# A change to a kernel

A Trainium2 kernel in raw Bass. Each change is traced through the code before it is run; then its result is given, and at the end why.

## The inputs

From the reference program:

~~~python
kernel_name = 'mk_xattn_seq_d4_seqx_r2_4af5ff'
~~~

The reference program's inputs, by name, type and shape:

~~~text
x: float32 [2, 2048, 512]
ctx_2048: float32 [2, 77, 1024]
mask_S_fk1: float32 [2048]
mask_S_fk0: float32 [2048]
L0_xattn_Wq: float32 [512, 1024]
L0_xattn_Wk: float32 [1024, 1024]
L0_xattn_Wv: float32 [1024, 1024]
L0_xattn_Wo: float32 [1024, 512]
L0_xattn_bo: float32 [512]
L0_xattn_token_indices_A: int32 [2]
L0_xattn_token_indices_B: int32 [2]
L1_xattn_wq: float32 [512, 512]
L1_xattn_wk: float32 [1024, 128]
L1_xattn_wv: float32 [1024, 128]
L1_xattn_wo: float32 [512, 512]
L1_xattn_norm_w: float32 [512]
L2_xattn_Wq: float32 [512, 1024]
L2_xattn_Wk: float32 [1024, 1024]
L2_xattn_Wv: float32 [1024, 1024]
L2_xattn_Wo: float32 [1024, 512]
L2_xattn_bo: float32 [512]
L2_xattn_token_indices_A: int32 [2]
L2_xattn_token_indices_B: int32 [2]
L3_xattn_wq: float32 [512, 512]
L3_xattn_wk: float32 [1024, 128]
L3_xattn_wv: float32 [1024, 128]
L3_xattn_wo: float32 [512, 512]
L3_xattn_norm_w: float32 [512]
~~~

## The kernel

This version passes the check below. Parts that the changes do not touch are left out, as marked.

~~~python
from contextlib import ExitStack
import numpy as np
import concourse.bass as bass
from concourse import mybir
ALU = mybir.AluOpType
ACT = mybir.ActivationFunctionType
X = mybir.AxisListType.X
F32 = mybir.dt.float32
F32R = mybir.dt.float32r
I32 = mybir.dt.int32
P = 128
ROUNDS = 2
BATCH, ROWS, C = 2, 2048, 512
TOK, CTX = 77, 1024
HEADS = 16
DENSE_D, GROUP_D, KV_HEADS = 64, 32, 4
INNER = HEADS * DENSE_D
KEYS = HEADS * TOK
TILES = ROWS // P
CT, XT = C // P, CTX // P
# ... lines 21 to 39 left out
GROUP_CHUNKS = [range(g * 4 * TOK // P, ((g + 1) * 4 * TOK - 1) // P + 1) for g in range(KV_HEADS)]
FIRST_SLOT = [sum(len(x) for x in GROUP_CHUNKS[:g]) for g in range(KV_HEADS + 1)]
SLOTS = FIRST_SLOT[KV_HEADS]
def window_start(p):
    return p * 2 * TOK // P * P
WINDOW_AT = [0]
for _p in range(PAIRS):
    WINDOW_AT.append(WINDOW_AT[-1] + (-(-(_p + 1) * 2 * TOK // P)) * P - window_start(_p))
def build(nc, x, ctx_t, mask_a, mask_b, d_wq_t, d_wk, d_wv, d_wo, d_bo, d_idx,
          g_wq, g_wk, g_wv, g_wo, g_norm, ident_c, half_c, quarter_c, member_c, select_c, spread_c, token_c, out):
    ctx = ExitStack()
    with ctx:
        def sem(name):
            return ctx.enter_context(nc.semaphore(name))
# ... lines 54 to 59 left out
        select = sb("select", [TOK, TOK + P], F32R)
        spread = sb("spread", [P, KV_HEADS * P], F32R)
        norm_sb = sb("norm_sb", [P, CT])
        ctx_sb = sb("ctx_sb", [P, XT, BATCH * TOK])
        x_ring = sb("x_ring", [P, TILES, C])
        wst = [sb("wst0", [P, XT, C])]
        with ExitStack() as s:
            wst.append(sb("wst1", [P, XT, C], F32, s))
# ... lines 68 to 70 left out
        sb("wst1_place", [P, XT, C])
        small = sb("small", [P, 88])
        banks = ctx.enter_context(nc.psum_tensor("banks", [P, 8, BANK], F32))
# ... lines 74 to 78 left out
        with ExitStack() as s:
# ... lines 80 to 83 left out
            gk = sb("gk", [P, KV_HEADS, 2, BATCH, 4 * TOK], F32R, s)
            gv = sb("gv", [P, BATCH, SLOTS, 2, P], F32R, s)
        with ExitStack() as s:
            select_raw = sb("select_raw", [TOK, TOK + P], F32, s)
            spread_raw = sb("spread_raw", [P, KV_HEADS * P], F32, s)
# ... lines 89 to 123 left out
        with ExitStack() as s:
            sb("gxt_place", [P, 2 * CT * 2 * P], F32, s)
            k1 = sb("k1", [P, 2, BATCH * TOK], F32R, s)
            v1 = sb("v1", [P, BATCH, 2, P], F32R, s)
# ... lines 128 to 131 left out
        g_sum = [small[:, 16:32], small[:, 0:16]]
        g_rcp_of = [small[:, 32:48], small[:, 56:72]]
        g_row_max = small[:, 72:88]
        ssq = small[:, 48:50]
        rms = small[:, 50:52]
        mean_sq = small[:, 52:54]
        exponent = small[:, 54:56]
        x_mid = nc.dram_tensor("x_mid", [BATCH, TILES, P, C], F32, kind="Internal").ap()
        const_in = sem("const_in")
        passed = sem("passed")
        stage_done = sem("stage_done")
        x_there = sem("x_there")
        x_in = [sem(f"x_in{i}") for i in range(TILES)]
        x_out = [sem(f"x_out{i}") for i in range(TILES)]
# ... lines 146 to 151 stand in the diff
        kbd_ready, vbd_ready, zero_done = sem("kbd_ready"), sem("vbd_ready"), sem("zero_done")
        kt_raw, kt_hi_made, kt_lo_made = sem("kt_raw"), sem("kt_hi_made"), sem("kt_lo_made")
        vt_raw, vt_hi_made, vt_lo_made = sem("vt_raw"), sem("vt_hi_made"), sem("vt_lo_made")
        bias_link = sem("bias_link")
        d_xt_raw, d_xt_hi, d_xt_lo = sem("d_xt_raw"), sem("d_xt_hi"), sem("d_xt_lo")
        d_scores, d_biased, d_max = sem("d_scores"), sem("d_biased"), sem("d_max")
        d_shifted, d_exp, d_sum, d_rcp = sem("d_shifted"), sem("d_exp"), sem("d_sum"), sem("d_rcp")
        d_probs, d_bo_added = sem("d_probs"), sem("d_bo_added")
        d_pt_raw, d_pt_hi, d_pt_lo = sem("d_pt_raw"), sem("d_pt_hi"), sem("d_pt_lo")
        d_out = sem("d_out")
        consts_raw = sem("consts_raw")
        g_proj, kv_hi, kv_lo = sem("g_proj"), sem("kv_hi"), sem("kv_lo")
        k_spread, k_built = sem("k_spread"), sem("k_built")
        v_spread, v_built = sem("v_spread"), sem("v_built")
        wq_hi, wq_lo, wo_hi, wo_lo = sem("wq_hi"), sem("wq_lo"), sem("wo_hi"), sem("wo_lo")
        exponent_set = sem("exponent_set")
        g_sq, g_var, g_rms, g_xn = sem("g_sq"), sem("g_var"), sem("g_rms"), sem("g_xn")
        g_xt_raw, g_xt_hi, g_xt_lo = sem("g_xt_raw"), sem("g_xt_hi"), sem("g_xt_lo")
        g_q, g_qt_hi, g_qt_lo = sem("g_q"), sem("g_qt_hi"), sem("g_qt_lo")
        g_scores, g_max, g_shifted, g_exp = sem("g_scores"), sem("g_max"), sem("g_shifted"), sem("g_exp")
        g_sum_done, g_rcp, g_probs = sem("g_sum_done"), sem("g_rcp"), sem("g_probs")
        g_pt_raw, g_pt_hi, g_pt_lo = sem("g_pt_raw"), sem("g_pt_hi"), sem("g_pt_lo")
        g_o, g_ot_hi, g_ot_lo = sem("g_o"), sem("g_ot_hi"), sem("g_ot_lo")
        g_out = sem("g_out")
        STAGES = 2
        def stage_end(eng, rnd, n):
            eng.drain().then_inc(stage_done, 1)
            eng.wait_ge(stage_done, 4 * STAGES * rnd + 4 * (n + 1))
            eng.sem_inc(passed, 1)
        def sweep(eng, first, last, loops, step):
            i = first
            for lo, hi in loops:
                while i < lo:
                    step(i, i)
                    i += 1
                with eng.Fori(0, (hi - lo) // UNROLL) as j:
                    for u in range(UNROLL):
                        step(UNROLL * j + (lo + u), lo + u)
                i = hi
            while i <= last:
                step(i, i)
                i += 1
        def there(i, d, lo=0, n=TILES):
            return not isinstance(i, int) or lo <= i + d < n
        def duo(m, d):
            return there(m, d, 0, ALL_DUOS)
        def product(pe, dst, pairs, first=True, last=True, check=True):
            n = 3 * len(pairs)
            at = 0
            for (a_hi, a_lo), (b_hi, b_lo) in pairs:
                for a, b in ((a_hi, b_hi), (a_hi, b_lo), (a_lo, b_hi)):
                    mm = pe.matmul(dst, a, b, start=first and at == 0, stop=last and at == n - 1,
                                   skip_group_check=not check)
                    at += 1
            return mm
        GROUPS = [(ct, h0, nh) for ct in range(CT) for h0, nh in S_BANKS]
        KT_BANKS = (0, 1, 2, 6)
        VT_BANKS = (3, 4, 5)
        HALF = len(GROUPS) // 2
        def key_table_pe(pe, visit, numbers):
            for n in numbers:
                ct, h0, nh = GROUPS[n]
                if n >= len(KT_BANKS):
                    pe.wait_ge(kt_lo_made, visit * len(GROUPS) + n - len(KT_BANKS) + 1)
                for p in range(h0 // 2, (h0 + nh) // 2):
                    at = (p - h0 // 2) * 2 * TOK
                    mm = pe.matmul(banks[:, KT_BANKS[n % 4], at:at + 2 * TOK], wst[0][:, p, ct * P:(ct + 1) * P],
                                   k_bd[:, p, :], start=True, stop=True)
                mm.then_inc(kt_raw, 1)
        def value_table_pe(pe, visit):
            pe.wait_ge(vbd_ready, visit + 1)
            for c in range(CHUNKS):
                if c >= len(VT_BANKS):
                    pe.wait_ge(vt_lo_made, visit * CHUNKS + c - len(VT_BANKS) + 1)
                for p in pairs_of(c):
                    at = WINDOW_AT[p] + c * P - window_start(p)
# ... lines 228 to 233 stand in the diff
            def turn_x(i, u):
                pe.wait_ge(xs_ready, g0 + i + 1)
                for ct in range(CT):
                    mm = pe.transpose(banks[:, 6, ct * P:(ct + 1) * P], xs[:, u % 2, ct * P:(ct + 1) * P], ident[:, :])
                mm.then_inc(d_xt_raw, 1)
            def step(i, u):
                g = g0 + i
                if there(i, -2):
                    if isinstance(i, int) and i == 2:
                        pe.wait_ge(vt_lo_made, CHUNKS * (visit + 1))
                    pe.wait_ge(d_probs, g - 1)
                    for k, (c0, ncs) in enumerate(T_BANKS):
                        if there(i, -3):
                            pe.wait_ge(d_pt_lo, 3 * g - 8 + k)
                        for c in range(c0, c0 + ncs):
                            mm = pe.transpose(banks[0:rows_of(c), 3 + k, (c - c0) * P:(c - c0 + 1) * P],
                                              probs[:, u % 2, c * P:c * P + rows_of(c)], ident[:, :])
                        mm.then_inc(d_pt_raw, 1)
                if isinstance(i, int) and i == TILES and b < BATCH - 1:
                    pe.wait_ge(kbd_ready, visit + 2)
                    pe.wait_ge(d_biased, 3 * (g0 + TILES))
# ... lines 255 to 260 stand in the diff
                        if there(i, -1):
                            pe.wait_ge(d_biased, 3 * g - 2 + k)
                        cols = slice(h0 * TOK, (h0 + nh) * TOK)
                        product(pe, banks[:, k, 0:nh * TOK],
                                [((xt_hi[:, u % 2, ct, :], xt_lo[:, u % 2, ct, :]), (kt_hi[:, ct, cols], kt_lo[:, ct, cols]))
                                 for ct in range(CT)]).then_inc(d_scores, 1)
                if there(i, 1, 1):
                    turn_x(i + 1, u + 1)
                if there(i, -2):
                    if there(i, -3) or b:
                        pe.wait_ge(x_updated, a0 + i - 2)
                    for c in range(CHUNKS):
                        if c % 4 == 0:
                            pe.wait_ge(d_pt_lo, 3 * g - 5 + c // 4)
                        r = rows_of(c)
                        mm = product(pe, banks[:, 7, :], [((pt_hi[0:r, c, :], pt_lo[0:r, c, :]), (vt_hi[0:r, c, :], vt_lo[0:r, c, :]))],
# ... lines 277 to 328 stand in the diff
                d = d0 + m
                for k, (h0, nh) in enumerate(S_BANKS):
                    if side == 0 and duo(m, -1):
                        pe.wait_ge(g_shifted, 6 * d - 2 + k)
                    if side == 1:
                        pe.wait_ge(g_shifted, 6 * d + 1 + k)
                    for grp in range(h0 // 4, -(-(h0 + nh) // 4)):
                        lo, hi = max(h0, 4 * grp), min(h0 + nh, 4 * grp + 4)
                        cols = slice((lo - 4 * grp) * TOK, (hi - 4 * grp) * TOK)
                        own = slice(side * P, (side + 1) * P)
                        mm = product(pe, banks[:, k, (lo - h0) * TOK:(hi - h0) * TOK],
                                     [((qt_hi[:, u % 2, grp, own], qt_lo[:, u % 2, grp, own]),
                                       (gk[:, grp, 0, u // DUOS, cols], gk[:, grp, 1, u // DUOS, cols]))])
                    mm.then_inc(g_scores, 1)
            def turn_probs(t, side, before):
                pe.wait_ge(g_probs, t + 1)
                for k, (c0, ncs) in enumerate(T_BANKS):
                    if before:
                        pe.wait_ge(g_pt_lo, 3 * t - 2 + k)
                    for c in range(c0, c0 + ncs):
                        mm = pe.transpose(banks[0:rows_of(c), 3 + k, (c - c0) * P:(c - c0 + 1) * P],
                                          g_pr[:, side, c * P:c * P + rows_of(c)], ident[:, :])
                    mm.then_inc(g_pt_raw, 1)
            def step(m, u):
                d = d0 + m
                if duo(m, 0):
                    pe.wait_ge(g_qt_lo, 2 * d + 2)
                    if isinstance(m, int) and m == 0:
                        pe.wait_ge(k_built, KV_HEADS * (rnd + 1))
# ... lines 358 to 370 stand in the diff
                        mm = product(pe, banks[:, 6 + g // 2, g % 2 * 2 * P:(g % 2 + 1) * 2 * P],
                                     [((gq_hi[:, ct, g * P:(g + 1) * P], gq_lo[:, ct, g * P:(g + 1) * P]),
# ... lines 373 to 380 stand in the diff
                    pe.wait_ge(g_pt_lo, 6 * d)
                    for g in range(KV_HEADS):
                        if g % 2 == 0:
                            if duo(m, 1):
                                pe.wait_ge(g_qt_lo, 2 * d + 3 + g // 2)
                            elif duo(m, -2):
                                pe.wait_ge(x_updated, a0 + 2 * m - 3 + g // 2)
                        mm = product(pe, banks[:, 6 + g // 2, g % 2 * 2 * P:(g % 2 + 1) * 2 * P],
                                     [((gv[0:rows_of(c), (u - 1) // DUOS, FIRST_SLOT[g] + n, 0, :],
                                         gv[0:rows_of(c), (u - 1) // DUOS, FIRST_SLOT[g] + n, 1, :]),
                                       (gpt_hi[0:rows_of(c), c, :], gpt_lo[0:rows_of(c), c, :]))
                                      for n, c in enumerate(GROUP_CHUNKS[g])])
                        if g % 2:
                            mm.then_inc(g_o, 1)
                if isinstance(m, int) and m == 0:
                    pe.wait_ge(v_built, BATCH * V_LOADS * (rnd + 1))
                if duo(m, 0):
                    turn_probs(2 * d, 0, duo(m, -1))
                if duo(m, 2):
                    pe.wait_ge(g_xn, d + 3)
                    if duo(m, 0):
                        pe.wait_ge(g_shifted, 6 * d + 5)
                    for side in range(2):
                        for ct in range(CT):
                            mm = pe.transpose(banks[:, side, ct * P:(ct + 1) * P], xn[:, side, ct * P:(ct + 1) * P], ident[:, :])
                        mm.then_inc(g_xt_raw, 1)
                if duo(m, -1):
                    if isinstance(m, int) and m == 1:
                        pe.wait_ge(wo_lo, rnd + 1)
                    pe.wait_ge(g_ot_lo, 2 * d)
                    for side in range(2):
# ... lines 412 to 429 stand in the diff
                             (bo_sb, d_bo[bass.ds(rnd, 1)].rearrange("r p n -> p (r n)"))):
                act.dma_start(dst[:, :], src).then_inc(aux_in, 16)
            for n in range(4):
                for t in range(4 * n, 4 * n + 4):
                    act.wait_ge(proj_done, 16 * rnd + t + 1)
                    act.activation((k_t if t < PAIRS else v_t)[:, t % PAIRS, :], banks[:, t % 8, 0:BATCH * TOK],
                                   ACT.Copy).then_inc(proj_read, 1)
                act.dma_start(wst[n % 2][:, :, :], parts[n + 2]).then_inc(w_in[n % 2], 16)
        def key_table_act(act, visit, numbers):
            for n in numbers:
                ct, h0, nh = GROUPS[n]
                act.wait_ge(kt_raw, visit * len(GROUPS) + n + 1)
                act.activation(kt_hi[:, ct, h0 * TOK:(h0 + nh) * TOK], banks[:, KT_BANKS[n % 4], 0:nh * TOK],
                               ACT.Copy).then_inc(kt_hi_made, 1)
        def dense_act(act, rnd, b):
            visit = rnd * BATCH + b
            g0 = visit * TILES
            def xt_part(i, u):
                act.wait_ge(d_xt_raw, g0 + i + 1)
                if there(i, -2):
                    act.wait_ge(d_scores, 3 * (g0 + i) - 3)
                act.activation(xt_hi[:, u % 2, :, :].rearrange("p t n -> p (t n)"), banks[:, 6, :],
                               ACT.Copy).then_inc(d_xt_hi, 1)
            def step(i, u):
                g = g0 + i
# ... lines 455 to 460 left out
                if isinstance(i, int) and i == TILES and b < BATCH - 1:
                    key_table_act(act, visit + 1, range(HALF))
                if isinstance(i, int) and i == TILES + 1 and b < BATCH - 1:
# ... lines 464 to 472 left out
            for c in range(CHUNKS):
                r = rows_of(c)
                act.wait_ge(vt_raw, visit * CHUNKS + c + 1)
                act.activation(vt_hi[0:r, c, :], banks[0:r, VT_BANKS[c % 3], :], ACT.Copy).then_inc(vt_hi_made, 1)
            sweep(act, 0, TILES + 1, [TILE_LOOP], step)
        def copy_probs(act, k, bank, dst):
            c0, ncs = T_BANKS[k]
            full = ncs if rows_of(c0 + ncs - 1) == P else ncs - 1
            ins = act.activation(dst[:, c0:c0 + full, :], banks[:, bank, 0:full * P].rearrange("p (c n) -> p c n", n=P), ACT.Copy)
            if full < ncs:
                c, r = c0 + full, rows_of(c0 + full)
                ins = act.activation(dst[0:r, c, :], banks[0:r, bank, full * P:ncs * P], ACT.Copy)
            return ins
        def rest_of_probs(dve, k, bank, hi, lo):
            c0, ncs = T_BANKS[k]
            full = ncs if rows_of(c0 + ncs - 1) == P else ncs - 1
            at = slice(c0, c0 + full)
            ins = dve.tensor_tensor(lo[:, at, :], banks[:, bank, 0:full * P].rearrange("p (c n) -> p c n", n=P),
                                    hi[:, at, :].bitcast(F32), ALU.subtract)
            if full < ncs:
                c, r = c0 + full, rows_of(c0 + full)
                ins = dve.tensor_tensor(lo[0:r, c, :], banks[0:r, bank, full * P:ncs * P],
# ... lines 495 to 498 left out
        def ring(m, u, k):
            return slot((2 * m + k) % TILES if isinstance(m, int) else 2 * m + (k - TILES * (u // DUOS)))
        def group_act(act, rnd, x0):
# ... lines 502 to 509 left out
            def step(m, u):
# ... lines 511 to 515 left out
                if duo(m, 1):
                    for half_of in range(2):
                        act.wait_ge(g_q, 2 * d + 3 + half_of)
                        act.activation(qt_hi[:, (u + 1) % 2, 2 * half_of:2 * half_of + 2, :],
                                       banks[:, 6 + half_of, :].rearrange("p (g n) -> p g n", g=2), ACT.Copy).then_inc(g_qt_hi, 1)
                for half_of in range(2):
                    if duo(m, -1):
                        act.wait_ge(g_o, 2 * d - 1 + half_of)
                        act.activation(ot_hi[:, 2 * half_of:2 * half_of + 2, :],
                                       banks[:, 6 + half_of, :].rearrange("p (g n) -> p g n", g=2), ACT.Copy).then_inc(g_ot_hi, 1)
# ... lines 526 to 537 left out
                if duo(m, 2):
                    for side in range(2):
                        act.wait_ge(g_xt_raw, 2 * d + 5 + side)
                        act.activation(duo_columns(gxt_hi[:, :, :], side), banks[:, side, :].rearrange("p (t n) -> p t n", t=CT),
                                       ACT.Copy).then_inc(g_xt_hi, 1)
                if duo(m, 3):
                    act.wait_ge(g_rms, d + 4)
                    act.sem_inc(passed, 1)
                    for side in range(2):
                        ins = act.activation(xn[:, side, :], ring(m, u, 6 + side), ACT.Copy, scale=rms[:, side:side + 1])
                    ins.then_inc(g_xn, 1)
            act.wait_ge(gw_in, 80 * rnd + 80)
            for ct in range(CT):
                act.activation(gq_hi[:, ct, :], wst[1][:, ct, :], ACT.Copy, scale=norm_sb[:, ct:ct + 1]).then_inc(wq_hi, 1)
            step(-3, -3)
            act.wait_ge(g_proj, 3 * rnd + 1)
# ... lines 554 to 560 stand in the diff
        BIAS_LINKS = 20
        def bias_dve(dve, rnd):
            links = 0
            def linked(ins):
                nonlocal links
                links += 1
                ins.then_inc(bias_link, 1)
                dve.wait_ge(bias_link, BIAS_LINKS * rnd + links)
            dve.wait_ge(aux_in, 80 * rnd + 80)
            linked(dve.tensor_copy(idx_f[:, 0:4], idx_i[:, :]))
            linked(dve.tensor_scalar(idx_f[:, 4:8], idx_f[:, 0:4], float(TOK), None, ALU.add))
            for n in range(8):
                linked(dve.tensor_scalar(hot[:, n, :], tok_sb[:, :], idx_f[:, n:n + 1], None, ALU.is_equal))
            for n, m in ((0, 1), (0, 4), (0, 5), (2, 3), (2, 6), (2, 7)):
# ... lines 575 to 577 left out
            def outer(dst, s, n):
                mask = m_sb[:, s, :].unsqueeze(2).broadcast_to([P, TILES, TOK])
                token = hot[:, n, :].unsqueeze(1).broadcast_to([P, TILES, TOK])
# ... lines 581 to 586 left out
        def block_diagonal_k(dve, rnd, b):
            dve.tensor_tensor(k_bd[:, :, :].rearrange("p q (h k) -> p q h k", k=TOK),
                              k_t[:, :, b * TOK:(b + 1) * TOK].unsqueeze(2).broadcast_to([P, PAIRS, 2, TOK]),
                              half[:, :].unsqueeze(1).unsqueeze(3).broadcast_to([P, PAIRS, 2, TOK]),
                              ALU.mult).then_inc(kbd_ready, 1)
        def block_diagonal_v(dve, rnd, b):
            dve.wait_ge(zero_done, rnd * BATCH + b + 1)
            for p in range(PAIRS):
                at = WINDOW_AT[p] + 2 * TOK * p - window_start(p)
                ins = dve.tensor_tensor(v_bd[:, at:at + 2 * TOK].rearrange("p (h k) -> p h k", k=TOK),
                                        v_t[:, p, b * TOK:(b + 1) * TOK].unsqueeze(1).broadcast_to([P, 2, TOK]),
                                        half[:, :].unsqueeze(2).broadcast_to([P, 2, TOK]), ALU.mult)
            ins.then_inc(vbd_ready, 1)
        def key_table_dve(dve, visit, numbers):
            for n in numbers:
                ct, h0, nh = GROUPS[n]
                cols = slice(h0 * TOK, (h0 + nh) * TOK)
                dve.wait_ge(kt_hi_made, visit * len(GROUPS) + n + 1)
                dve.tensor_tensor(kt_lo[:, ct, cols], banks[:, KT_BANKS[n % 4], 0:nh * TOK], kt_hi[:, ct, cols].bitcast(F32),
                                  ALU.subtract).then_inc(kt_lo_made, 1)
        def slot(i):
            return x_ring[:, i, :] if isinstance(i, int) else x_ring[:, bass.ds(i, 1), :].rearrange("p a n -> p (a n)")
        def heads3(ap, nh):
            return ap.rearrange("p (h k) -> p h k", h=nh)
        def dense_dve(dve, rnd, b):
            visit = rnd * BATCH + b
            g0, a0 = visit * TILES, (rnd * 2 * BATCH + b) * TILES
            def xt_rest(i, u):
                dve.wait_ge(d_xt_hi, g0 + i + 1)
                dve.tensor_tensor(xt_lo[:, u % 2, :, :].rearrange("p t n -> p (t n)"), banks[:, 6, :],
                                  xt_hi[:, u % 2, :, :].rearrange("p t n -> p (t n)").bitcast(F32), ALU.subtract).then_inc(d_xt_lo, 1)
            def step(i, u):
                g = g0 + i
# ... lines 620 to 628 left out
                if isinstance(i, int) and i == TILES and b < BATCH - 1:
                    key_table_dve(dve, visit + 1, range(HALF))
                if isinstance(i, int) and i == TILES + 1 and b < BATCH - 1:
                    block_diagonal_v(dve, rnd, b + 1)
                    key_table_dve(dve, visit + 1, range(HALF, len(GROUPS)))
                if there(i, 0):
                    bias = bias8[:, i, :] if isinstance(i, int) else bias8[:, bass.ds(i, 1), :].rearrange("p a n -> p (a n)")
                    for k, (h0, nh) in enumerate(S_BANKS):
                        dve.wait_ge(d_scores, 3 * g + k + 1)
                        dve.tensor_tensor(heads3(pr[:, h0 * TOK:(h0 + nh) * TOK], nh), heads3(banks[:, k, 0:nh * TOK], nh),
                                          bias.unsqueeze(1).broadcast_to([P, nh, TOK]), ALU.add).then_inc(d_biased, 1)
                if there(i, 1, 1):
                    xt_rest(i + 1, u + 1)
                if there(i, 0):
                    wide = heads3(pr, HEADS)
                    dve.wait_ge(d_biased, 3 * g + 3)
                    dve.tensor_reduce(row_max, wide, X, ALU.max).then_inc(d_max, 1)
                    dve.wait_ge(d_max, g + 1)
                    dve.tensor_tensor(wide, wide, row_max.unsqueeze(2).broadcast_to([P, HEADS, TOK]),
# ... lines 648 to 653 left out
                    dve.tensor_tensor(wide, wide, row_rcp.unsqueeze(2).broadcast_to([P, HEADS, TOK]),
                                      ALU.mult).then_inc(d_probs, 1)
                if isinstance(i, int) and i == TILES - 2 and b < BATCH - 1:
                    block_diagonal_k(dve, rnd, b + 1)
            if b == 0:
                dve.wait_ge(proj_read, 16 * rnd + PAIRS)
                block_diagonal_k(dve, rnd, b)
                dve.wait_ge(proj_read, 16 * rnd + 2 * PAIRS)
                block_diagonal_v(dve, rnd, b)
                key_table_dve(dve, visit, range(len(GROUPS)))
            xt_rest(0, 0)
            for c in range(CHUNKS):
                r = rows_of(c)
                dve.wait_ge(vt_hi_made, visit * CHUNKS + c + 1)
                dve.tensor_tensor(vt_lo[0:r, c, :], banks[0:r, VT_BANKS[c % 3], :], vt_hi[0:r, c, :].bitcast(F32),
                                  ALU.subtract).then_inc(vt_lo_made, 1)
# ... lines 670 to 678 stand in the diff
                        rows = banks[0:r, bank, c % 2 * 2 * P:(c % 2 + 1) * 2 * P].rearrange("p (a n) -> p a n", a=2)
                        for g in range(KV_HEADS):
                            if c not in GROUP_CHUNKS[g]:
                                continue
                            s0 = FIRST_SLOT[g] + c - GROUP_CHUNKS[g][0]
                            ins = dve.tensor_tensor(gv[0:r, b, s0, :, :].rearrange("p a (r n) -> p a r n", r=4),
                                                    rows[:, :, g * GROUP_D:(g + 1) * GROUP_D].unsqueeze(2).broadcast_to([r, 2, 4, GROUP_D]),
                                                    member[0:r, s0, :].unsqueeze(1).unsqueeze(3).broadcast_to([r, 2, 4, GROUP_D]),
                                                    ALU.mult)
                    ins.then_inc(v_built, 1)
            def shift(t, side):
                for k, (h0, nh) in enumerate(S_BANKS):
                    scores = heads3(banks[:, k, 0:nh * TOK], nh)
                    top = g_row_max[:, h0:h0 + nh]
# ... lines 693 to 695 left out
                    dve.tensor_tensor(heads3(g_pr[:, side, h0 * TOK:(h0 + nh) * TOK], nh), scores,
                                      top.unsqueeze(2).broadcast_to([P, nh, TOK]), ALU.subtract).then_inc(g_shifted, 1)
# ... lines 698 to 702 left out
            def probs_rest(t, side):
                for k in range(len(T_BANKS)):
                    dve.wait_ge(g_pt_hi, 3 * t + k + 1)
                    rest_of_probs(dve, k, 3 + k, duo_columns(gpt_hi[:, :, :], side), duo_columns(gpt_lo[:, :, :], side)).then_inc(g_pt_lo, 1)
            def two_groups(ap, n):
                return ap.rearrange("p (g n) -> p g n", g=n)
            def q_rest(d, u, half_of):
                dve.wait_ge(g_qt_hi, 2 * d + 3 + half_of)
                own = slice(2 * half_of, 2 * half_of + 2)
                dve.tensor_tensor(qt_lo[:, (u + 1) % 2, own, :], two_groups(banks[:, 6 + half_of, :], 2),
                                  qt_hi[:, (u + 1) % 2, own, :].bitcast(F32), ALU.subtract).then_inc(g_qt_lo, 1)
            def step(m, u):
                d = d0 + m
                if duo(m, 0):
# ... lines 717 to 730 stand in the diff
                    for half_of in range(2):
                        own = slice(2 * half_of, 2 * half_of + 2)
                        dve.wait_ge(g_ot_hi, 2 * d - 1 + half_of)
                        dve.tensor_tensor(ot_lo[:, own, :], two_groups(banks[:, 6 + half_of, :], 2),
                                          ot_hi[:, own, :].bitcast(F32), ALU.subtract).then_inc(g_ot_lo, 1)
                if duo(m, 0):
                    denominators(2 * d + 1, 1)
                    probs_rest(2 * d, 0)
                if duo(m, 2):
                    for side in range(2):
                        dve.wait_ge(g_xt_hi, 2 * d + 5 + side)
                        dve.tensor_tensor(duo_columns(gxt_lo[:, :, :], side), two_groups(banks[:, side, :], CT),
                                          duo_columns(gxt_hi[:, :, :], side).bitcast(F32), ALU.subtract).then_inc(g_xt_lo, 1)
                if duo(m, -1):
                    for side in range(2):
                        dve.wait_ge(g_out, 2 * d - 1 + side)
                        own = ring(m, u, side - 2)
                        dve.tensor_tensor(own, banks[:, 6 + side, :], own, ALU.add).then_inc(x_updated, 1)
            for ct in range(CT):
                dve.wait_ge(wq_hi, CT * rnd + ct + 1)
                dve.scalar_tensor_tensor(gq_lo[:, ct, :], wst[1][:, ct, :], norm_sb[:, ct:ct + 1], gq_hi[:, ct, :].bitcast(F32),
                                         ALU.mult, ALU.subtract).then_inc(wq_lo, 1)
            dve.wait_ge(kv_hi, 3 * rnd + 1)
# ... lines 754 to 771 stand in the diff
            def normalise(t, side):
                pool.wait_ge(g_rcp, t + 1)
                wide = heads3(g_pr[:, side, :], HEADS)
                pool.tensor_tensor(wide, wide, g_rcp_of[side].unsqueeze(2).broadcast_to([P, HEADS, TOK]),
                                   ALU.mult).then_inc(g_probs, 1)
            def step(m, u):
                d = d0 + m
                if duo(m, 0):
                    normalise(2 * d, 0)
                    normalise(2 * d + 1, 1)
                if duo(m, 3):
                    pool.wait_ge(g_sq, 2 * d + 8)
                    if duo(m, 2):
                        pool.wait_ge(g_xn, d + 3)
                    pool.sem_inc(passed, 1)
                    pool.tensor_scalar(mean_sq, ssq, 1.0 / C, EPS, ALU.mult, ALU.add).then_inc(g_var, 1)
                    pool.wait_ge(g_var, d + 4)
                    pool.tensor_tensor(rms, mean_sq, exponent, ALU.pow).then_inc(g_rms, 1)
            for m in range(-3, 0):
                step(m, m)
            pool.wait_ge(wo_hi, rnd + 1)
            pool.sem_inc(passed, 1)
            pool.tensor_tensor(go_lo[:, :, :], wst[0][:, 4:8, :], go_hi[:, :, :].bitcast(F32), ALU.subtract).then_inc(wo_lo, 1)
            sweep(pool, 0, ALL_DUOS - 1, DUO_LOOPS, step)
        block = ctx.enter_context(nc.Block())
        @block.tensor
        def _(pe):
# ... lines 799 to 807 stand in the diff
                            mm = pe.matmul(banks[:, t % 8, 0:BATCH * TOK], wst[n % 2][:, kt, m * P:(m + 1) * P],
                                           ctx_sb[:, kt, :], start=kt == 0, stop=kt == XT - 1)
                        mm.then_inc(proj_done, 1)
                for b in range(BATCH):
                    dense_pe(pe, rnd, b)
                stage_end(pe, rnd, 0)
                group_pe(pe, rnd, (rnd * 2 * BATCH + BATCH) * TILES)
                stage_end(pe, rnd, 1)
        @block.scalar
        def _(act):
            act.wait_ge(consts_raw, 16 * 2)
            act.activation(select[:, :], select_raw[:, :], ACT.Copy)
            act.activation(spread[:, :], spread_raw[:, :], ACT.Copy)
            with act.Fori(0, ROUNDS) as rnd:
# ... lines 822 to 838 left out
        def _(pool):
            pool.memset(exponent, -0.5).then_inc(exponent_set, 1)
            pool.wait_ge(exponent_set, 1)
            with pool.Fori(0, ROUNDS) as rnd:
                for b in range(BATCH):
# ... lines 844 to 847 left out
                    for i in range(TILES):
# ... lines 849 to 858 left out
                        if i == 3 and b == BATCH - 1:
                            pool.wait_ge(vt_raw, BATCH * CHUNKS * (rnd + 1))
                            pool.sem_inc(passed, 1)
                            for dst, src in ((kv_weights(0), of_round(g_wk, rnd)), (kv_weights(1), of_round(g_wv, rnd)),
                                             (wst[0][:, 4:8, :], of_round(g_wo, rnd)), (wst[1][:, 0:4, :], of_round(g_wq, rnd)),
                                             (norm_sb[:, :], g_norm[bass.ds(rnd, 1)].rearrange("r p n -> p (r n)"))):
                                pool.dma_start(dst, src).then_inc(gw_in, 16)
                stage_end(pool, rnd, 0)
                group_pool(pool, rnd)
                stage_end(pool, rnd, 1)
        @block.sync
        def _(sp):
            sp.dma_start(ctx_sb[:, :, :], ctx_t.rearrange("(t p) n -> p t n", p=P)).then_inc(const_in, 16)
            for dst, src in ((ident[:, :], ident_c), (half[:, :], half_c), (quarter[:, :], quarter_c), (member[:, :, :], member_c)):
                sp.dma_start(dst, src).then_inc(const_in, 16)
            sp.dma_start(select_raw[:, :], select_c).then_inc(consts_raw, 16)
            sp.dma_start(spread_raw[:, :], spread_c).then_inc(consts_raw, 16)
            x_t = x.rearrange("b (t p) n -> b t p n", p=P)
            out_t = out.rearrange("b (t p) n -> b t p n", p=P)
            sp.wait_ge(w_in[0], 48)
            for i in range(TILES):
                sp.dma_start(x_ring[:, i, :], x_t[0, i]).then_inc(x_in[i], 16)
            def announce(i, s):
                sp.wait_ge(x_in[i], 16 * s + 16)
                sp.sem_inc(x_there, 1)
            for i in range(TILES - AHEAD):
                announce(i, 0)
            def stage(s, dst, src, src_ready=None):
                def load(i):
                    sp.wait_ge(x_out[i], 16 * s + 16)
                    sp.dma_start(x_ring[:, i, :], src[i]).then_inc(x_in[i], 16)
                for i in range(TILES):
                    sp.wait_ge(x_updated, TILES * s + i + 1)
                    sp.dma_start(dst[i], x_ring[:, i, :]).then_inc(x_out[i], 16)
                    if src is not None and i >= 1:
                        load(i - 1)
                    if i < AHEAD:
                        announce(i + TILES - AHEAD, s)
                    elif src is not None:
# ... lines 898 to 902 left out
            with sp.Fori(1, ROUNDS * 2 - 1) as t:
# ... lines 904 to 907 left out
            for i in range(TILES):
                sp.wait_ge(x_out[i], 16 * ROUNDS * 4)
def constants():
# ... lines 911 to 915 left out
    return {
# ... lines 917 to 921 left out
        "spread_c": np.concatenate([(rows[:, None] == g * GROUP_D + rows[None, :] % GROUP_D).astype(np.float32)
                                    for g in range(KV_HEADS)], axis=1),
        "token_c": np.ascontiguousarray(np.broadcast_to(np.arange(TOK, dtype=np.float32), (P, TOK))),
    }
def kernel(**inputs):
# ... lines 927 to 935 left out
    arrays = {
# ... lines 937 to 947 left out
        "g_wk": both_g("wk"),
        "g_wv": both_g("wv"),
# ... lines 950 to 960 left out
~~~

## The check

Each version is built for the chip and then run in the instruction-level simulator with its race detector on. The run must end, and the outputs must be finite and agree with the reference within bounds. A version can fail by a data race, a semaphore race, a deadlock, NaN or inf, wrong values, a read of memory that it has not written, or a refusal by the build. The simulator fills memory that was never written with NaN and refuses most reads of bytes that still belong to an earlier tile. The race detector takes semaphore waits and drains, with what follows from them, as order. Queue order serves between TensorE's matmuls and transposes, except in the row-tile case below; on another engine it does not order a compute instruction's write after an earlier compute instruction's read, whatever the distance. It also counts as data races, when nothing orders them, two engines on one PSUM bank and 32-partition quadrant, reads included; two matmuls from different row tiles of one tiling mode into one bank and quadrant; and two Pool instructions in which different Q7 cores both read or both write the same 16 partitions, the cores being counted from each operand's start partition. A wait on an engine's compute instruction covers its earlier compute instructions. Most reads of SBUF or PSUM bytes last written under another tensor's name are refused, padding included.

## Change 1, to the kernel above

~~~diff
--- before.py
+++ after.py
@@ -146,6 +146,7 @@
         xs_ready = sem("xs_ready")
         x_updated = sem("x_updated")
         w_in = [sem("w_in0"), sem("w_in1")]
+        w_first = sem("w_first")
         gw_in = sem("gw_in")
         aux_in = sem("aux_in")
         proj_done, proj_read = sem("proj_done"), sem("proj_read")
@@ -228,6 +229,17 @@
                     mm = pe.matmul(banks[0:rows_of(c), VT_BANKS[c % 3], :], v_bd[:, at:at + rows_of(c)], wst[1][:, p, :],
                                    start=p == pairs_of(c)[0], stop=p == pairs_of(c)[-1])
                 mm.then_inc(vt_raw, 1)
+        def group_project_k(pe, rnd):
+            pe.wait_ge(gw_in, 80 * rnd + 80)
+            for kt in range(XT):
+                mm = pe.matmul(banks[:, 2, 0:BATCH * TOK], kv_weights(0)[:, kt, :], ctx_sb[:, kt, :], start=kt == 0, stop=kt == XT - 1)
+            mm.then_inc(g_proj, 1)
+        def group_project_v(pe):
+            for b in range(BATCH):
+                for kt in range(XT):
+                    mm = pe.matmul(banks[0:TOK, b, 0:P], ctx_sb[:, kt, b * TOK:(b + 1) * TOK], kv_weights(1)[:, kt, :],
+                                   start=kt == 0, stop=kt == XT - 1)
+                mm.then_inc(g_proj, 1)
         def dense_pe(pe, rnd, b):
             visit = rnd * BATCH + b
             g0, a0 = visit * TILES, (rnd * 2 * BATCH + b) * TILES
@@ -255,6 +267,11 @@
                     key_table_pe(pe, visit + 1, range(HALF))
                 if isinstance(i, int) and i == TILES + 1 and b < BATCH - 1:
                     key_table_pe(pe, visit + 1, range(HALF, len(GROUPS)))
+                if isinstance(i, int) and i == TILES and b == BATCH - 1:
+                    pe.wait_ge(d_biased, 3 * (g0 + TILES))
+                    group_project_k(pe, rnd)
+                if isinstance(i, int) and i == TILES + 1 and b == BATCH - 1:
+                    group_project_v(pe)
                 if there(i, 0):
                     pe.wait_ge(d_xt_lo, g + 1)
                     for k, (h0, nh) in enumerate(S_BANKS):
@@ -277,52 +294,39 @@
                                      first=c == 0, last=c == CHUNKS - 1)
                     mm.then_inc(d_out, 1)
             if b == 0:
-                pe.wait_ge(w_in[0], 48 * rnd + 48)
+                pe.wait_ge(w_in[0], 48 * (rnd + 1))
                 pe.wait_ge(kbd_ready, visit + 1)
                 pe.wait_ge(proj_read, 16 * rnd + 16)
                 key_table_pe(pe, visit, range(len(GROUPS)))
             pe.wait_ge(kt_lo_made, len(GROUPS) * (visit + 1))
             turn_x(0, 0)
             if b == 0:
-                pe.wait_ge(w_in[1], 48 * rnd + 48)
+                pe.wait_ge(w_in[1], 48 * (rnd + 1))
             value_table_pe(pe, visit)
             sweep(pe, 0, TILES + 1, [TILE_LOOP], step)
+        K_BANKS = (5, 2, 3, 4)
         V_BANKS = 3
         V_LOADS = CHUNKS // 2
-        def v_load(b, n):
-            return 3 + (b * V_LOADS + n) % V_BANKS, b * V_LOADS + n
         def kv_weights(n):
             return wst[0][:, 2 * n:2 * n + 2, :].rearrange("p a n -> p (a n)").rearrange("p (t n) -> p t n", t=XT)
         def group_pe(pe, rnd, a0):
             d0 = rnd * ALL_DUOS
-            def project():
-                pe.wait_ge(gw_in, 80 * rnd + 80)
-                wk, wv = kv_weights(0), kv_weights(1)
-                for kt in range(XT):
-                    mm = pe.matmul(banks[:, 2, 0:BATCH * TOK], wk[:, kt, :], ctx_sb[:, kt, :], start=kt == 0, stop=kt == XT - 1)
-                mm.then_inc(g_proj, 1)
-                for b in range(BATCH):
-                    for kt in range(XT):
-                        mm = pe.matmul(banks[0:TOK, 3 + b, 0:P], ctx_sb[:, kt, b * TOK:(b + 1) * TOK], wv[:, kt, :],
-                                       start=kt == 0, stop=kt == XT - 1)
-                    mm.then_inc(g_proj, 1)
             def spread_k():
+                pe.wait_ge(kv_lo, 3 * rnd + 1)
                 for g in range(KV_HEADS):
-                    if g == 0:
-                        pe.wait_ge(kv_lo, 3 * rnd + 1)
-                    pe.matmul(banks[:, (5, 6, 7, 2)[g], 0:2 * BATCH * TOK], spread[:, g * P:(g + 1) * P],
+                    pe.matmul(banks[:, K_BANKS[g], 0:2 * BATCH * TOK], spread[:, g * P:(g + 1) * P],
                               k1[:, :, :].rearrange("p a n -> p (a n)"), start=True, stop=True).then_inc(k_spread, 1)
-            def spread_v(b):
-                pe.wait_ge(kv_lo, 3 * rnd + 3)
-                if b == 0:
-                    pe.wait_ge(k_built, KV_HEADS * rnd + 1)
-                for n in range(V_LOADS):
-                    bank, at = v_load(b, n)
-                    if at >= V_BANKS:
+            def spread_v(numbers):
+                for at in numbers:
+                    b, n = at // V_LOADS, at % V_LOADS
+                    if at < V_BANKS:
+                        pe.wait_ge(k_built, KV_HEADS * rnd + (3, 4, 4)[at])
+                    else:
                         pe.wait_ge(v_built, BATCH * V_LOADS * rnd + at - V_BANKS + 1)
                     for c in (2 * n, 2 * n + 1):
                         r = rows_of(c)
-                        mm = pe.matmul(banks[0:r, bank, c % 2 * 2 * P:(c % 2 + 1) * 2 * P], select[:, c * P % TOK:c * P % TOK + r],
+                        mm = pe.matmul(banks[0:r, 3 + at % V_BANKS, c % 2 * 2 * P:(c % 2 + 1) * 2 * P],
+                                       select[:, c * P % TOK:c * P % TOK + r],
                                        v1[0:TOK, b, :, :].rearrange("p a n -> p (a n)"), start=True, stop=True)
                     mm.then_inc(v_spread, 1)
             def scores(m, u, side):
@@ -358,13 +362,14 @@
                     if duo(m, 1):
                         pe.wait_ge(g_xt_lo, 2 * d + 4)
                     scores(m, u, 0)
+                if isinstance(m, int) and m == 0:
+                    spread_v(range(6, 9))
                 if duo(m, -1):
                     turn_probs(2 * d - 1, 1, True)
                 if duo(m, 1):
                     pe.wait_ge(g_xt_lo, 2 * d + 4)
                     if isinstance(m, int) and m == -1:
                         pe.wait_ge(wq_lo, CT * (rnd + 1))
-                        pe.wait_ge(k_built, KV_HEADS * rnd + 3)
                     for g in range(KV_HEADS):
                         if g % 2 == 0 and duo(m, -2):
                             pe.wait_ge(x_updated, a0 + 2 * m - 3 + g // 2)
@@ -373,8 +378,10 @@
                                        (gxt_hi[:, ct, :], gxt_lo[:, ct, :])) for ct in range(CT)])
                         if g % 2:
                             mm.then_inc(g_q, 1)
+                        if isinstance(m, int) and m == -1 and g % 2:
+                            spread_v(range(0, 3) if g == 1 else range(3, 5))
                 if isinstance(m, int) and m == 0:
-                    spread_v(1)
+                    spread_v(range(9, BATCH * V_LOADS))
                 if duo(m, 0):
                     scores(m, u, 1)
                 if duo(m, -1):
@@ -412,18 +419,19 @@
                         own = slice(side * P, (side + 1) * P)
                         product(pe, banks[:, 6 + side, :], [((ot_hi[:, ct, own], ot_lo[:, ct, own]), (go_hi[:, ct, :], go_lo[:, ct, :]))
                                                             for ct in range(CT)]).then_inc(g_out, 1)
-            project()
+            pe.wait_ge(kv_lo, 3 * rnd + 3)
             step(-2, -2)
             spread_k()
             step(-1, -1)
-            spread_v(0)
+            spread_v(range(5, 6))
             sweep(pe, 0, ALL_DUOS, DUO_LOOPS, step)
         def of_round(w, rnd):
             return w[bass.ds(rnd, 1)].rearrange("r (t p) n -> p (r t) n", p=P)
         def dense_project_act(act, rnd):
             parts = [of_round(w, rnd)[:, :, q * C:(q + 1) * C] for w in (d_wk, d_wv) for q in range(2)]
             parts += [of_round(d_wq_t, rnd), of_round(d_wo, rnd)]
-            act.dma_start(wst[0][:, :, :], parts[0]).then_inc(w_in[0], 16)
+            act.dma_start(wst[0][:, :, 0:2 * P], parts[0][:, :, 0:2 * P]).then_inc(w_first, 16)
+            act.dma_start(wst[0][:, :, 2 * P:4 * P], parts[0][:, :, 2 * P:4 * P]).then_inc(w_in[0], 16)
             act.dma_start(wst[1][:, :, :], parts[1]).then_inc(w_in[1], 16)
             for dst, src in ((tok_sb, token_c), (idx_i, d_idx[bass.ds(rnd, 1)].rearrange("r p n -> p (r n)")),
                              (m_sb[:, 0, :], mask_a), (m_sb[:, 1, :], mask_b),
@@ -554,7 +562,7 @@
             act.activation(k1[:, 0, :], banks[:, 2, 0:BATCH * TOK], ACT.Copy).then_inc(kv_hi, 1)
             for b in range(BATCH):
                 act.wait_ge(g_proj, 3 * rnd + b + 2)
-                act.activation(v1[0:TOK, b, 0, :], banks[0:TOK, 3 + b, 0:P], ACT.Copy).then_inc(kv_hi, 1)
+                act.activation(v1[0:TOK, b, 0, :], banks[0:TOK, b, 0:P], ACT.Copy).then_inc(kv_hi, 1)
             step(-2, -2)
             act.activation(go_hi[:, :, :], wst[0][:, 4:8, :], ACT.Copy).then_inc(wo_hi, 1)
             sweep(act, -1, ALL_DUOS, DUO_LOOPS, step)
@@ -670,9 +678,10 @@
             sweep(dve, 0, TILES + 2, [TILE_LOOP], step)
         def group_dve(dve, rnd):
             d0 = rnd * ALL_DUOS
-            def build_v(b):
-                for n in range(V_LOADS):
-                    bank, at = v_load(b, n)
+            def build_v(numbers):
+                for at in numbers:
+                    b, n = at // V_LOADS, at % V_LOADS
+                    bank = 3 + at % V_BANKS
                     dve.wait_ge(v_spread, BATCH * V_LOADS * rnd + at + 1)
                     for c in (2 * n, 2 * n + 1):
                         r = rows_of(c)
@@ -717,14 +726,22 @@
                     shift(2 * d, 0)
                 if duo(m, -1):
                     probs_rest(2 * d - 1, 1)
+                if isinstance(m, int) and m == 0:
+                    build_v(range(6, 8))
                 if duo(m, 1):
                     q_rest(d, u, 0)
+                if isinstance(m, int) and m == -1:
+                    build_v(range(0, 3))
                 if duo(m, 0):
                     denominators(2 * d, 0)
+                if isinstance(m, int) and m == 0:
+                    build_v(range(8, 9))
                 if duo(m, 1):
                     q_rest(d, u, 1)
+                if isinstance(m, int) and m == -1:
+                    build_v(range(3, 5))
                 if isinstance(m, int) and m == 0:
-                    build_v(1)
+                    build_v(range(9, BATCH * V_LOADS))
                 if duo(m, 0):
                     shift(2 * d + 1, 1)
                 if duo(m, -1):
@@ -754,18 +771,18 @@
             dve.tensor_tensor(k1[:, 1, :], banks[:, 2, 0:BATCH * TOK], k1[:, 0, :].bitcast(F32), ALU.subtract).then_inc(kv_lo, 1)
             for b in range(BATCH):
                 dve.wait_ge(kv_hi, 3 * rnd + b + 2)
-                dve.tensor_tensor(v1[0:TOK, b, 1, :], banks[0:TOK, 3 + b, 0:P], v1[0:TOK, b, 0, :].bitcast(F32),
+                dve.tensor_tensor(v1[0:TOK, b, 1, :], banks[0:TOK, b, 0:P], v1[0:TOK, b, 0, :].bitcast(F32),
                                   ALU.subtract).then_inc(kv_lo, 1)
             step(-2, -2)
             for g in range(KV_HEADS):
                 dve.wait_ge(k_spread, KV_HEADS * rnd + g + 1)
                 dve.tensor_tensor(gk[:, g, :, :, :].rearrange("p a b (r k) -> p (a b) r k", k=TOK),
-                                  banks[:, (5, 6, 7, 2)[g], 0:2 * BATCH * TOK].rearrange("p (b k) -> p b k", k=TOK).unsqueeze(2)
+                                  banks[:, K_BANKS[g], 0:2 * BATCH * TOK].rearrange("p (b k) -> p b k", k=TOK).unsqueeze(2)
                                   .broadcast_to([P, 2 * BATCH, 4, TOK]),
                                   quarter[:, :].unsqueeze(1).unsqueeze(3).broadcast_to([P, 2 * BATCH, 4, TOK]),
                                   ALU.mult).then_inc(k_built, 1)
             step(-1, -1)
-            build_v(0)
+            build_v(range(5, 6))
             sweep(dve, 0, ALL_DUOS, DUO_LOOPS, step)
         def group_pool(pool, rnd):
             d0 = rnd * ALL_DUOS
@@ -799,9 +816,15 @@
             pe.wait_ge(const_in, 16 * 5)
             with pe.Fori(0, ROUNDS) as rnd:
                 for n in range(4):
-                    pe.wait_ge(w_in[n % 2], 48 * rnd + 16 * (n // 2 + 1))
                     for m in range(4):
                         t = 4 * n + m
+                        if n == 0:
+                            if m == 0:
+                                pe.wait_ge(w_first, 16 * rnd + 16)
+                            if m == 2:
+                                pe.wait_ge(w_in[0], 48 * rnd + 16)
+                        elif m == 0:
+                            pe.wait_ge(w_in[n % 2], 48 * rnd + 16 * (n // 2 + 1))
                         if t >= 8:
                             pe.wait_ge(proj_read, 16 * rnd + t - 7)
                         for kt in range(XT):
~~~

### Trace

**1. Diff hunks, in order.**
- New semaphore `w_first`.
- `group_project_k` writes bank 2 and `group_project_v` writes banks 0 and 1. Both read `wst[0]` and `ctx_sb` and increment `g_proj`.
- `dense_pe` calls them at i = 16 and i = 17 of the last batch.
- `group_pe`: `project` is removed, `K_BANKS = (5, 2, 3, 4)`, and `spread_v` takes load numbers with new waits.
- PE `step`: loads 6-8 and 9 at m = 0; loads 0-2 and 3-4 at m = -1; the `k_built` + 3 wait is removed. Load 5 follows `step(-1)`, and a `kv_lo` wait comes before `step(-2)`.
- `dense_project_act`: the first weight DMA is split in two.
- ACT and DVE read V from bank `b` instead of `3 + b`.
- DVE: `build_v` is split to match.
- The PE projection loop gets new waits.

**2. Split weight load.** Does any matmul meet columns that have not landed? t = 0 and 1 read columns 0:256 of `wst[0]` and follow `w_first` 16·rnd+16. t = 2 and 3 read 256:512 and follow `w_in[0]` 48·rnd+16. n = 1 waits `w_in[1]` 48·rnd+16, n = 2 waits `w_in[0]` 48·rnd+32, and n = 3 waits `w_in[1]` 48·rnd+32.
`w_in[0]` still rises by 48 a round: second half, `parts[2]`, `parts[4]`. Can increments of two DMAs mix? `parts[2]` is issued after ACT waits `proj_done` 16·rnd+4, and t = 3 ran behind both earlier waits. The Trainium skill's DMA page says that only the full 16 means all data landed, and each wait is for a full 16. The overwrite of `wst[0]` also sits behind that `proj_done`. Nothing is open here.

**3. Projection in the dense stage, weights.** `pe.wait_ge(gw_in, 80 * rnd + 80)` covers all five Pool DMAs. Pool issues them at i = 3 of b = 1 after `vt_raw` 20·(rnd+1). That wait on PE also covers the key tables that PE issued earlier from `wst[0]`. PE's `vt_raw` for visit 1 comes before its sweep, so Pool cannot be waiting for i = 16, and there is no cycle. `kv_weights` is defined later in `build` but before any call runs.

**4. Projection, banks.** Could DVE still read banks 0-2? Their dense readers are the bias adds, and `pe.wait_ge(d_biased, 3 * (g0 + TILES))` counts all 48 of a visit. At i = 16 and 17, `there(i, 0)` is false, so no scores follow. The tail transposes use banks 3-5 and the output uses bank 7. Key tables, which also use banks 0-2, run only for b < 1. `product` on bank 7 touches none of them. The conflict does not arise.

**5. ACT and DVE reads of k1 and v1.** ACT waits `g_proj` 3·rnd+1, +2, +3 for banks 2, 0, 1, which is the order of the increments. DVE follows each `kv_hi`, so while DVE reads bank 2, ACT is on bank 0 at the soonest. PE's transposes in `step(-2)` overwrite banks 0 and 1; the new `pe.wait_ge(kv_lo, 3 * rnd + 3)` stands ahead of them. DVE's third subtract waited for ACT's third copy, so both readers are finished.
Can that wait hang? DVE reaches it from `wq_hi` and `kv_hi`. ACT's `step(-3)` needs `g_rms` from Pool, and Pool's m = -3 needs `g_sq`. The printed parts of this path need nothing from PE's group stage; some ACT lines of `step` are left out. The old code also produced `g_xn` there before PE's `step(-2)`.

**6. spread_k.** Banks 5, 2, 3, 4 receive 308 columns each. Bank 2 was last read by the k1 subtract, covered by `kv_lo`. Banks 3-5 were last read in the dense stage, before `stage_end`. DVE reads `K_BANKS[g]` in the same order after `k_spread`. Bank and reader agree.

**7. Removed `k_built` wait before q.** It guarded banks 6 and 7, which K no longer uses. At m = -1 the q products write 6 and 7 for the first time in the stage, so `stage_end` separates the dense readers. The removed `k_built` + 1 in the old `spread_v` guarded bank 5; `(3, 4, 4)[at]` replaces it.

**8. spread_v, first trips.** Load 0 uses bank 3 = `K_BANKS[2]` and needs 3 builds, waiting for 3. Load 1 uses bank 4 = `K_BANKS[3]` and waits for 4. Load 2 uses bank 5 = `K_BANKS[0]` and waits for 4 where 1 would do. Is v1 complete? The `kv_lo` + 3 wait is already behind PE.
Loads 3, 4, 5 wait `v_built` +1, +2, +3; loads 6, 7, 8 wait +4, +5, +6; load 9 waits +7. Each names the load three earlier in the same bank. DVE's order is 0-2, 3-4, 5, 6-7, 8, 9, so the counter is in load order. b = at // 5 and n = at % 5 give 0..4 twice, matching both sides.

**9. Deadlock across PE, ACT and DVE at m = -1.** PE: q half 0, loads 0-2, q half 1, loads 3-4. DVE: k builds, `q_rest` 0, builds 0-2, `q_rest` 1, builds 3-4. `q_rest` 0 needs ACT's copy of bank 6, released by `g_q` before the loads. Loads 3-4 need builds 0-1, which depend only on loads 0-1. Builds 3-4 need loads 3-4, which come before PE's transposes for m = 1. Load 5 needs build 2, which DVE has passed. It proceeds.

**10. At m = 0.** PE: scores 0, loads 6-8, q half 0, q half 1, load 9, scores 1. Load 8 needs build 5, done before DVE's `step(0)`. DVE: shift 0, builds 6-7, `q_rest` 0, denominators, build 8, `q_rest` 1, build 9. Load 9 needs build 6. That comes before `q_rest` 0, whose source PE has already issued by then. Denominators depend on ACT's exponentials after shift 0, not on load 9. No cycle appears.
Scores 0 write banks 0-2: bank 2 is behind `k_built` 4·(rnd+1), and banks 0 and 1 are behind `g_xt_lo` 2·d+4.

**11. End of v.** `pe.wait_ge(v_built, BATCH * V_LOADS * (rnd + 1))` remains before `turn_probs`, so banks 3-5 are free and gv is full before its first use in m = 1. The last v1 read keeps its place before that wait, so a later overlay of v1 is no earlier than before. `start=True` twice in a bank clears bits and not data, as the Trainium skill's PSUM page states, and neither half accumulates afterwards. Bank halves are 256 columns, and the last chunk has 80 rows on both sides.

**12. Weighing.** No fault was found. The riskiest new access is the `step(-2)` transposes into banks 0 and 1 that hold the V projections; `pe.wait_ge(kv_lo, 3 * rnd + 3)` closes it. Next is load 0 over K's bank 3, closed by `k_built` + 3. The remaining doubt lies in lines left out, chiefly ACT's `step`. A pass is forecast.

Verdict before the run: it passes the check (chance of passing: 88 in 100).

### Result

The version passed the check.

## Why change 1 passed

A near version failed with a semaphore race:

~~~text
SemaphoreRace: PE (I-63) waits for semaphore $138 w_in0 >= 16, which can be met by Activation (I-5374) (incremented it to 16) and also by Activation (I-5379) (incremented it to 32): on hardware the wait may pass after either.
~~~

From that version to this one (the hunks that bear on the fault; 4 others are left out):

~~~diff
--- before.py
+++ after.py
@@ -147,4 +147,5 @@
         x_updated = sem("x_updated")
         w_in = [sem("w_in0"), sem("w_in1")]
+        w_first = sem("w_first")
         gw_in = sem("gw_in")
         aux_in = sem("aux_in")
@@ -431,6 +431,6 @@
             parts = [of_round(w, rnd)[:, :, q * C:(q + 1) * C] for w in (d_wk, d_wv) for q in range(2)]
             parts += [of_round(d_wq_t, rnd), of_round(d_wo, rnd)]
-            for cols in (slice(0, 2 * P), slice(2 * P, 4 * P)):
-                act.dma_start(wst[0][:, :, cols], parts[0][:, :, cols]).then_inc(w_in[0], 16)
+            act.dma_start(wst[0][:, :, 0:2 * P], parts[0][:, :, 0:2 * P]).then_inc(w_first, 16)
+            act.dma_start(wst[0][:, :, 2 * P:4 * P], parts[0][:, :, 2 * P:4 * P]).then_inc(w_in[0], 16)
             act.dma_start(wst[1][:, :, :], parts[1]).then_inc(w_in[1], 16)
             for dst, src in ((tok_sb, token_c), (idx_i, d_idx[bass.ds(rnd, 1)].rearrange("r p n -> p (r n)")),
@@ -820,7 +820,10 @@
                         t = 4 * n + m
                         if n == 0:
-                            pe.wait_ge(w_in[0], W_LOADS[0] * rnd + 16 * (m // 2 + 1))
+                            if m == 0:
+                                pe.wait_ge(w_first, 16 * rnd + 16)
+                            if m == 2:
+                                pe.wait_ge(w_in[0], 48 * rnd + 16)
                         elif m == 0:
-                            pe.wait_ge(w_in[n % 2], W_LOADS[n % 2] * (rnd + 1) - 16 * (1 + (n < 2)))
+                            pe.wait_ge(w_in[n % 2], 48 * rnd + 16 * (n // 2 + 1))
                         if t >= 8:
                             pe.wait_ge(proj_read, 16 * rnd + t - 7)
~~~

The easiest place to break was the first weight load, now cut in two DMAs that ACT issues back to back with no wait between them. PE wants the first half alone before t = 0. The near version put both halves on one semaphore, `.then_inc(w_in[0], 16)`, and PE waited `W_LOADS[0] * rnd + 16 * (m // 2 + 1)`, which is 16 for m = 0 in round 0. The message says that `w_in0 >= 16` can be met by I-5374 or by I-5379, likely these two DMAs.

The Trainium skill's DMA page gives the rule: two DMAs in flight on one semaphore can fill each other's count, so 16 need not mean that the first has landed. On a chip t = 0 could then read stale weights (not run).

Here the first half has its own `w_first`, with the wait `16 * rnd + 16`. On `w_in[0]` the second half is alone in flight: `parts[2]` is issued only after `act.wait_ge(proj_done, 16 * rnd + t + 1)` for t = 3, and t = 3 stands behind PE's `w_in[0]` wait for `48 * rnd + 16`. Three loads of 16 keep the round at 48.

The moved projections hold by `d_biased`, `gw_in` and `kv_lo`.

The trace in hindsight. The forecast was right. Step 2 decided it: it asked whether increments of two DMAs mix and closed that with `proj_done` 16·rnd+4. It did not spell out that the two halves are in flight together and that `w_first` alone separates them, and step 12 ranked other accesses as riskiest. Steps 5 and 10 rested partly on left-out lines, namely ACT's `step` and the denominators. The pass settles, for the simulator, the doubt about those lines and the deadlock questions of steps 9 and 10.

To carry over. When one DMA is split so that work can start on its first part, check that no part which a wait does not count is in flight on the semaphore of that wait, and that the next DMA on that semaphore is issued only after an instruction behind the wait or after the increments that the wait counted.
